# A change to a kernel

A Trainium2 kernel in raw Bass. Each change is traced through the code before it is run; then its result is given, and at the end why.

## The inputs

From the reference program:

~~~python
kernel_name = 'mk_hybrid_d2_jaxref_r8_2f08df'
~~~

The reference program's inputs, by name, type and shape:

~~~text
L0_attn_a_hidden_states: float32 [1, 1024, 256]
L0_attn_a_Wq: float32 [256, 256]
L0_attn_a_bq: float32 [256]
L0_attn_a_Wk: float32 [256, 256]
L0_attn_a_bk: float32 [256]
L0_attn_a_Wv: float32 [256, 256]
L0_attn_a_bv: float32 [256]
L0_attn_a_Wo: float32 [256, 256]
L0_attn_a_bo: float32 [256]
L0_attn_a_truth_gate: float32 [1]
L0_attn_a_balance_gate: float32 [1]
L0_attn_a_order_gate: float32 [1]
L0_attn_a_justice_gate: float32 [1]
L0_attn_a_harmony_gate: float32 [1]
L0_attn_b_Wq: float32 [256, 192]
L0_attn_b_Wk: float32 [256, 192]
L0_attn_b_Wv: float32 [256, 384]
L0_attn_b_Wa: float32 [256, 6]
L0_attn_b_Wb: float32 [256, 6]
L0_attn_b_Wg: float32 [256, 384]
L0_attn_b_Wo: float32 [384, 256]
L0_attn_b_conv_wq: float32 [192, 4]
L0_attn_b_conv_wk: float32 [192, 4]
L0_attn_b_conv_wv: float32 [384, 4]
L0_attn_b_A_log: float32 [6]
L0_attn_b_dt_bias: float32 [6]
L0_attn_b_norm_weight: float32 [64]
L0_ffn_W_up: float32 [1024, 256]
L0_ffn_W_gate: float32 [1024, 256]
L0_ffn_W_down: float32 [256, 1024]
L1_attn_a_key: float32 [2, 256, 256]
L1_attn_a_value: float32 [2, 256, 256]
L1_attn_a_Wqkv: float32 [768, 256]
L1_attn_a_Wproj: float32 [256, 256]
L1_attn_a_bproj: float32 [256]
L1_attn_b_Wqd: float32 [256, 64]
L1_attn_b_Wqu: float32 [64, 256]
L1_attn_b_Wqr: float32 [64, 1024]
L1_attn_b_Wkvd: float32 [256, 64]
L1_attn_b_Wku: float32 [64, 256]
L1_attn_b_Wvu: float32 [64, 256]
L1_attn_b_Wkr: float32 [256, 64]
L1_attn_b_Wo: float32 [256, 256]
L1_ffn_gate_w: float32 [8, 256]
L1_ffn_w_up: float32 [704, 256]
L1_ffn_w_gate: float32 [704, 256]
L1_ffn_w_down: float32 [256, 704]
L1_ffn_up_A: float32 [8, 16, 256]
L1_ffn_up_B: float32 [8, 704, 16]
L1_ffn_gate_A: float32 [8, 16, 256]
L1_ffn_gate_B: float32 [8, 704, 16]
L1_ffn_down_A: float32 [8, 16, 704]
L1_ffn_down_B: float32 [8, 256, 16]
~~~

## The kernel

This version passes the check below. Parts that the changes do not touch are left out, as marked.

~~~python
from contextlib import ExitStack
import numpy as np
import concourse.bass as bass
from concourse import mybir
F32 = mybir.dt.float32
BF16 = mybir.dt.bfloat16
U32 = mybir.dt.uint32
ALU = mybir.AluOpType
ACT = mybir.ActivationFunctionType
AX = mybir.AxisListType
P = 128
S = 1024
# ... lines 13 to 37 left out
        self.psum = self.ps("psum", [P, 8, HALF], F32)
# ... lines 39 to 55 left out
class Norm:
    PAIRS, BEHIND = NT // 2, 3
    def __init__(self, core, tag, scope, room=None):
        self.core, sem = core, lambda n: core.sem(f"{tag}_next_{n}")
# ... lines 60 to 65 left out
        core = self.core
# ... lines 67 to 76 left out
        core, two = self.core, slice(2 * p, 2 * p + 2)
# ... lines 78 to 85 left out
    def act(self, act):
        core = self.core
        def take(p):
            act.wait_ge(self.turned, p + 1)
            act.activation(core.XNT[:, :, 2 * p * P:(2 * p + 2) * P],
                           core.psum[:, p, :].rearrange("p (f n) -> p f n", f=KT), ACT.Copy).then_inc(self.taken, 1)
# ... lines 92 to 159 left out
        self.core, self.sources = core, sources
# ... lines 161 to 165 left out
        core, n = self.core, KT * DE // SLICES
# ... lines 167 to 171 left out
        self.half = core.sb("half_scales", [P, 2], F32, scope)
# ... lines 173 to 220 left out
def ternary_ffn(nc, core, tag, weights, loads):
    scale, ups, gates, downs = weights.scale, weights.ups, weights.gates, weights.downs
    X, XNT, psum = core.X, core.XNT, core.psum
# ... lines 224 to 227 left out
    with ExitStack() as tmp:
# ... lines 229 to 237 left out
        with nc.Block() as block:
# ... lines 239 to 267 left out
            def _(act):
                for half in range(NH2):
                    for k in range(KT):
                        act.activation(XP[:, 0, k, cols(half)], XNT[:, k, cols(half)], ACT.Copy).then_inc(x_high, 1)
                    for k in range(KT):
                        act.wait_ge(x_rest, half * KT + k + 1)
                        act.activation(XP[:, 1, k, cols(half)], xr[:, k, cols(half)], ACT.Copy).then_inc(x_mid, 1)
                for u in range(len(units) + 2):
# ... lines 276 to 281 left out
                    if 1 <= u <= len(units):
                        e, half = units[u - 1]
                        act.wait_ge(hid, u)
                        act.activation(HP[:, 0, e, cols(half)], h32[:, (u - 1) % 2, :], ACT.Copy).then_inc(h_high, 1)
                    if u >= 2:
                        e, half = units[u - 2]
                        act.wait_ge(h_rest, u - 1)
                        act.activation(HP[:, 1, e, cols(half)], hr[:, u % 2, :], ACT.Copy).then_inc(h_mid, 1)
# ... lines 290 to 332 left out
def attention_heads(nc, core, tag, causal, V, O, q_max, k_max, keys, queries, shift_row, exp_kw,
                    shift_dt, mask=None, head_loads=None, prep=None, rope=None, aside=None):
    psum, ident = core.psum, core.ident
# ... lines 336 to 363 left out
    with ExitStack() as tmp:
# ... lines 365 to 380 left out
        with nc.Block() as block:
# ... lines 382 to 566 left out
            def _(act):
                def keep_out(h):
# ... lines 569 to 571 left out
                    act.activation(oT[:, h % 2, :], psum[:, PVB, 0:D], ACT.Copy).then_inc(o_kept, 1)
# ... lines 573 to 611 left out
def attention16(nc, core, tag, early, wv_d, wo_d, biases, gates, pos_d, next_loads, aside=None):
    X, XNT, psum, ident = core.X, core.XNT, core.psum, core.ident
    sem = lambda n: core.sem(f"{tag}_{n}")
    wq, wk, first_loaded, _ = early
    with ExitStack() as tmp:
# ... lines 617 to 619 left out
        with ExitStack() as tmp2:
# ... lines 621 to 636 left out
            hi, r1, mid, lo = (sem(n) for n in ("high", "rest", "middle", "low"))
# ... lines 638 to 653 left out
            class Prep:
# ... lines 655 to 689 left out
                def act(act):
                    def keep_full(n, half):
                        which, f = ORDER[n] // 2, ORDER[n] % 2
                        act.wait_ge(qk_ready, NH2 * n + half + 1)
                        if n >= 2:
                            act.wait_ge(r1, n - 1)
                            act.wait_ge(hi, n - 1)
# ... lines 697 to 701 left out
                    def high(n):
                        act.wait_ge(full_done, NH2 * (n + 1))
                        act.activation(parts[:, ORDER[n], 0, :], full[:, n % 2, :], ACT.Copy).then_inc(hi, 1)
                    def middle(n):
                        act.wait_ge(r1, n + 1)
                        act.activation(parts[:, ORDER[n], 1, :], rest[:, n % 2, :], ACT.Copy).then_inc(mid, 1)
                    def keep_v(t):
                        act.wait_ge(v_ready, 2 * (t // 2) + 2)
                        act.activation(V[:, t, :, 0:HD], psum[:, 4 + t // 2, (t % 2) * D:(t % 2 + 1) * D].rearrange(
                            "p (h d) -> p h d", d=HD), ACT.Copy,
# ... lines 712 to 733 left out
                def split(eng, n):
                    eng.wait_ge(hi, n + 1)
                    if n >= 2:
                        eng.wait_ge(lo, n - 1)
# ... lines 738 to 741 left out
                def split_low(eng, n):
                    eng.wait_ge(mid, n + 1)
                    eng.tensor_tensor(parts[:, ORDER[n], 2, :], rest[:, n % 2, :], parts[:, ORDER[n], 1, :],
                                      ALU.subtract).then_inc(lo, 1)
# ... lines 746 to 775 left out
            class Stacks:
                @staticmethod
                def stack(sp, h):
# ... lines 779 to 787 left out
                    sp.wait_ge(hi, n + 1)
                    copies(QS, f, 0, ROWS_012, 3)
                    sp.wait_ge(hi, n + 2)
# ... lines 791 to 795 left out
                    sp.wait_ge(lo, n + 1)
                    copies(QS, f, 2, ROWS_0, 1)
                    sp.wait_ge(lo, n + 2)
# ... lines 799 to 821 left out
def project_out(nc, core, tag, O, wo, next_loads, tiles=KT, OT=None, xn=None):
    X, psum, ident = core.X, core.psum, core.ident
    turned, kept, ready, added = (core.sem(f"{tag}_{n}") for n in ("o_turned", "o_features", "proj", "added"))
    with ExitStack() as tmp:
        OT = core.sb("attended_features", [P, tiles, S], F32, tmp) if OT is None else OT
        norm = Norm(core, tag, tmp, xn)
        with nc.Block() as block:
# ... lines 829 to 852 left out
            def _(act):
                for n in range(NH2 * tiles):
                    half, f = n // tiles, n % tiles
                    act.wait_ge(turned, n + 1)
                    act.activation(OT[:, f, half * HALF:(half + 1) * HALF], psum[:, n % 4, :],
                                   ACT.Copy).then_inc(kept, 1)
# ... lines 859 to 866 left out
GH, GK, GV = 6, 32, 64
# ... lines 868 to 871 left out
T32, T16 = 32, 16
# ... lines 873 to 877 left out
NBT = 3
CB = GH * (S // P) // NBT
# ... lines 880 to 895 left out
def gated_delta(nc, core, tag, d, early):
    def keep_busy(pe, bank_of, n):
        for _ in range(n):
            pe.matmul(psum[:, bank_of, :], ident[:], XNT[:, 0, 0:HALF], start=True, stop=True)
    X, XNT, psum, ident = core.X, core.XNT, core.psum, core.ident
    sem = lambda n: core.sem(f"{tag}_{n}")
    with ExitStack() as tmp:
# ... lines 903 to 915 left out
        with ExitStack() as mid_scope:
# ... lines 917 to 922 left out
            outer = sbm("outer_products", [P, 2 * (T16 // 2) ** 2])
# ... lines 924 to 931 left out
            def compact_diagonals(act, pair):
                n, s = slot_of(2 * NT * pair)
                for q in range(4):
                    act.activation(AD[n][group(q), s:s + 2 * NT, :], EA[group(q), 2 * NT * pair:2 * NT * (pair + 1), group(q)],
                                   ACT.Copy).then_inc(compact[n], 1)
# ... lines 937 to 945 left out
            def diagonal(a):
                return a[:].rearrange("p (d r) -> p d r", d=2)[:, :, 0:T16 * T32].rearrange("p d (t j) -> p d t j", j=T32)
            def substitute(dve, n, steps):
                step = swept[n]
                a, t = diagonal(flat["minus_a_blocks"][n]), diagonal(flat["t_blocks"][n])
                if 0 in steps:
                    dve.wait_ge(t_eye, 16 * NG)
                    dve.wait_ge(laid[n], 1)
                for i in steps:
                    rows, cols = T16 - 1 - i, i + 1
                    prod = outer[:, 0:2 * rows * cols].rearrange("p (d t j) -> p d t j", d=2, j=cols)
                    if i:
                        dve.wait_ge(step, 2 * i)
                    dve.tensor_tensor(prod, a[:, :, i, i + 1:T16].unsqueeze(3).broadcast_to([P, 2, rows, cols]),
                                      t[:, :, i, 0:cols].unsqueeze(2).broadcast_to([P, 2, rows, cols]),
                                      ALU.mult).then_inc(step, 1)
                    dve.wait_ge(step, 2 * i + 1)
                    dve.tensor_tensor(t[:, :, i + 1:, 0:cols], t[:, :, i + 1:, 0:cols], prod,
                                      ALU.add).then_inc(step, 1)
                if T16 - 2 in steps:
                    dve.wait_ge(step, 2 * (T16 - 1))
# ... lines 967 to 977 left out
            with ExitStack() as tmp2:
# ... lines 979 to 982 left out
                with ExitStack() as tmp3:
# ... lines 984 to 998 left out
                    with nc.Block() as block:
# ... lines 1000 to 1053 left out
                        def _(act):
# ... lines 1055 to 1058 left out
                            for f in range(NF + 1):
# ... lines 1060 to 1062 left out
                                if f < NF:
                                    act.wait_ge(proj, f + 1)
                                    act.activation(Y[:, f, :], psum[:, 2 * (f % 2):2 * (f % 2) + 2, :
                                                                    ].rearrange("p a n -> p (a n)"),
                                                   ACT.Copy, scale=cw[:, f, TAPS - 1:TAPS]).then_inc(tapped, 1)
                                for t in GATES[f]:
                                    gate(t)
                                if f >= 1:
                                    for half in range(NH2):
                                        n = 2 * (f - 1) + half
                                        act.wait_ge(turned, n + 1)
                                        act.activation(YT[:, 4 * half:4 * half + 4, (f - 1) * P:f * P],
                                                       psum[:, 4 + n % 2, :].rearrange("p (t n) -> p t n", t=4),
                                                       ACT.Copy).then_inc(kept, 1)
                        @block.vector
                        def _(dve):
# ... lines 1079 to 1082 left out
                            dve.tensor_reduce(high_half[:], ident[:].rearrange("p (q a) -> p q a", a=T32)[:, :, T16:],
# ... lines 1084 to 1097 left out
                with ExitStack() as tmp3:
# ... lines 1099 to 1108 left out
                    with nc.Block() as block:
# ... lines 1110 to 1123 left out
                        def _(pe):
# ... lines 1125 to 1132 left out
                            keep_busy(pe, 7, 6)
                        @block.scalar
                        def _(act):
# ... lines 1136 to 1147 left out
                            act.activation(GT[:], psum[0:NT * GH, 2, 0:P], ACT.Copy).then_inc(gt_kept, 1)
# ... lines 1149 to 1199 left out
            with ExitStack() as tmp2:
# ... lines 1201 to 1215 left out
                with nc.Block() as block:
# ... lines 1217 to 1230 left out
                    def _(pe):
# ... lines 1232 to 1243 left out
                        def p_and_a(n):
# ... lines 1245 to 1250 left out
                            if n in (0, 2, 4):
                                keep_busy(pe, 2 + 2 * (n % 3), 1)
# ... lines 1253 to 1260 left out
                        for n in range(EACH):
                            if n == 2:
                                keep_busy(pe, 2, 1)
# ... lines 1264 to 1267 left out
                    def _(act):
                        def keep(n):
# ... lines 1270 to 1272 left out
                            act.activation(o[0:w, f, half * HALF:(half + 1) * HALF], psum[0:w, n % 2, :],
                                           ACT.Copy).then_inc(kept[0], 1)
# ... lines 1275 to 1320 left out
            TT = core.sb("t_inverse_transposed", [P, GH * NT, P], F32, mid_scope)
            nWT = core.sb("minus_w_features", [P, 2, S], F32, mid_scope)
            with ExitStack() as tmp2:
                sb2 = lambda n, shape, dt=F32: core.sb(n, shape, dt, tmp2)
                T64 = sb2("t_first_half", [P, GH * NT, P // 2])
                X32 = sb2("a_times_t", [P, NBT, CB, T32])
# ... lines 1327 to 1329 left out
                rows_placed, joined, y64_kept = ([sem(f"{n}_{b}") for b in range(NBT)] for n in
                                                 ("t_rows_placed", "other_blocks_joined", "y64_kept"))
                x_in, x_kept, y_in, w_in, w_kept = (sem(n) for n in ("x_in", "x_kept", "y_in", "w_in", "w_kept"))
                x64_in, x64_kept, y64_in = (sem(n) for n in ("x64_in", "x64_kept", "y64_in"))
                joined_first = sem("first_blocks_joined")
                W_OF = ((range(0, 4), P), (range(4, GH), QKW - P))
                chunks = lambda b: range(b * CB, (b + 1) * CB)
                blk = lambda b: slice(b * CB, (b + 1) * CB)
                bank = lambda b, i: psum[:, 2 * (b % BANKS) + i, 0:CB * T32].rearrange("p (c n) -> p c n", n=T32)
                last_half = lambda a, half: a[:, 2 * CB:].rearrange("p (h t) n -> p h t n", t=NT)[:, :, 4 * half:4 * half + 4]
                last_bank = lambda half: psum[:, 4 + half, :].rearrange("p (h t n) -> p h t n", t=4, n=P // 2)
                half_bank = lambda b: psum[:, 2 * (b % BANKS):2 * (b % BANKS) + 2, :].rearrange("p a (c n) -> p (a c) n", n=P // 2)[:, 0:CB]
                lo, hi = slice(0, P // 2), slice(P // 2, P)
                BANKS = 3
                def t_rows(q, c):
                    n, s = slot_of(c)
                    return AD[n][group(q), s, :]
                def t_columns(q, c):
                    n, s = slot_of(c)
                    return MA[n][group(q), s, :]
                X16 = lambda b: X32[:, b].rearrange("p c n -> p (c n)")
                sixteen = lambda a: a.rearrange("p (c n) -> p c n", n=T16)
                def keep_x16(act, b):
                    act.wait_ge(x16_in, b + 1)
                    act.activation(X16(b)[:, 0:CB * T16], psum[:, 2 * b, 0:CB * T16], ACT.Copy).then_inc(x16_kept, 1)
                def add_y16(dve, b):
                    n, s = slot_of(b * CB)
                    dve.wait_ge(y16_in, b + 1)
                    o = AD[n][:, s:s + CB, 0:T16]
                    dve.scalar_tensor_tensor(o, sixteen(psum[:, 2 * b + 1, 0:CB * T16]), high_half[:, 0:1], o,
                                             ALU.mult, ALU.add).then_inc(t32_done, 1)
                def place_rows(copy, b, **kw):
                    n, s = slot_of(b * CB)
                    for q in (0, 1):
                        copy(T64[group(q), blk(b), group(q)], AD[n][group(q), s:s + CB, :], **kw).then_inc(rows_placed[b], 1)
                def place_columns(copy, b, **kw):
                    n, s = slot_of(b * CB)
                    for q in range(4):
                        copy(TT[group(q), blk(b), group(q)], MA[n][group(q), s:s + CB, :], **kw).then_inc(columns_placed, 1)
                def join_first(copy, b, **kw):
                    copy(T64[group(1), blk(b), group(0)], bank(b, 0)[group(1)], **kw).then_inc(joined_first, 1)
                def join(copy, b, **kw):
                    for q in (0, 2):
                        copy(TT[group(q), blk(b), group(q + 1)], bank(b, 1)[group(q)], **kw).then_inc(joined[b], 1)
                with nc.Block() as block:
                    @block.tensor
                    def _(pe):
                        def w_features(f, half):
                            for b in (range(2), (2,))[f]:
                                pe.wait_ge(y64_kept[b], half + 1 if f else 1)
                                pe.wait_ge(joined[b], 2)
                                pe.wait_ge(columns_placed, 4 * b + 4)
                            if f:
                                pe.wait_ge(w_kept, half + 1)
                            for j in range(4):
                                t = 4 * half + j
                                for h in W_OF[f][0]:
                                    last = pe.matmul(psum[32 * (h % 4):32 * (h % 4) + 32, 6 + half, j * P:(j + 1) * P],
                                                     KBE[:, t, h, :], TT[:, h * NT + t, :], start=True, stop=True)
                            last.then_inc(w_in, 1)
                        def x16(b):
                            pe.wait_ge(t_turned[slot_of(b * CB)[0]], 1)
                            for i, c in enumerate(chunks(b)):
                                for q in range(4):
                                    last = pe.matmul(psum[group(q), 2 * b, i * T16:(i + 1) * T16], EA[group(q), c, group(q)],
                                                     t_rows(q, c)[:, 0:T16], start=True, stop=True)
                            last.then_inc(x16_in, 1)
                        def y16(b):
                            pe.wait_ge(t_turned[slot_of(b * CB)[0]], 2)
                            pe.wait_ge(x16_kept, b + 1)
                            for i, c in enumerate(chunks(b)):
                                for q in range(4):
                                    last = pe.matmul(psum[group(q), 2 * b + 1, i * T16:(i + 1) * T16], t_columns(q, c),
                                                     X16(b)[group(q), i * T16:(i + 1) * T16], start=True, stop=True)
                            last.then_inc(y16_in, 1)
                        def x32(b):
                            pe.wait_ge(t32_done, b + 1)
                            for i, c in enumerate(chunks(b)):
                                for q in (0, 2):
                                    last = pe.matmul(bank(b, 0)[group(q + 1), i], EA[group(q), c, group(q + 1)],
                                                     t_rows(q, c), start=True, stop=True)
                            last.then_inc(x_in, 1)
                        def y32(b):
                            pe.wait_ge(x_kept, 2 * (b + 1))
                            pe.wait_ge(t_turned[slot_of(b * CB)[0]], 3)
                            for i, c in enumerate(chunks(b)):
                                pe.matmul(bank(b, 0)[group(1), i], t_columns(1, c), X32[group(1), b, i],
                                          start=True, stop=True)
                            for i, c in enumerate(chunks(b)):
                                for q in (1, 3):
                                    last = pe.matmul(bank(b, 1)[group(q - 1), i], X32[group(q), b, i],
                                                     t_columns(q, c), start=True, stop=True)
                            last.then_inc(y_in, 1)
                        def x64_waits(b):
# ... lines 1424 to 1430 stand in the diff
                            if i == CB - 1:
                                last.then_inc(x64_in, 1)
                        def x64_last(half, i):
                            c = 2 * CB + NT * (i // 4) + 4 * half + i % 4
                            last = pe.matmul(last_bank(half)[hi, i // 4, i % 4], EA[lo, c, hi], T64[lo, c],
                                             start=True, stop=True)
                            if i == CB // 2 - 1:
                                last.then_inc(x64_in, 1)
                        def y64_waits(b):
                            pe.wait_ge(x64_kept, b + 1)
                            pe.wait_ge(columns_placed, 4 * min(b, 2) + 4)
                        def y64(b, i):
                            c = b * CB + i
                            last = pe.matmul(half_bank(b)[lo, i], T64[hi, c], TT[hi, c, hi], start=True, stop=True)
                            if i == CB - 1:
                                last.then_inc(y64_in, 1)
                        def y64_last(half, i):
                            c = 2 * CB + NT * (i // 4) + 4 * half + i % 4
                            last = pe.matmul(last_bank(half)[lo, i // 4, i % 4], T64[hi, c], TT[hi, c, hi],
                                             start=True, stop=True)
                            if i == CB // 2 - 1:
                                last.then_inc(y64_in, 1)
                        pe.wait_ge(swept[0], T16)
                        keep_busy(pe, 6, kept_busy)
# ... lines 1455 to 1466 stand in the diff
                            x64(1, i)
                            y64(0, i)
                        x32(2)
                        y64_waits(1)
                        for i in range(CB):
                            y64(1, i)
                        y32(2)
# ... lines 1474 to 1488 stand in the diff
                    @block.scalar
                    def _(act):
                        def keep_w(f, half):
                            w = W_OF[f][1]
                            act.wait_ge(w_in, NH2 * f + half + 1)
                            act.activation(nWT[0:w, f, half * HALF:(half + 1) * HALF], psum[0:w, 6 + half, :],
                                           ACT.Copy, scale=-1.0).then_inc(w_kept, 1)
                        def keep_x32(b):
                            act.wait_ge(x_in, b + 1)
                            for q in (1, 3):
                                act.activation(X32[group(q), b], bank(b, 0)[group(q)], ACT.Copy).then_inc(x_kept, 1)
                        def keep_x64(b):
                            act.wait_ge(x64_in, b + 1)
                            act.activation(T64[hi, blk(b)], half_bank(b)[hi], ACT.Copy).then_inc(x64_kept, 1)
                        copy = dict(func=ACT.Copy)
                        compact_diagonals(act, 2)
                        for o in (T64[group(0), :, group(1)], TT[group(1), :, group(0)], TT[group(3), :, group(2)],
                                  TT[hi, :, lo]):
                            rows, _, n = o.shape
                            act.activation(o, core.ones_sq[P - rows:, 0:n].unsqueeze(1).broadcast_to([rows, GH * NT, n]),
                                           ACT.Copy, scale=0.0).then_inc(zeroed, 1)
                        for b in range(2):
                            keep_x16(act, b)
                        for b in range(2):
                            act.wait_ge(t32_done, b + 1)
                            place_rows(act.activation, b, **copy)
                            keep_x32(b)
                        for b in range(2):
                            act.wait_ge(y_in, b + 1)
                            join_first(act.activation, b, **copy)
# ... lines 1519 to 1529 stand in the diff
                        keep_w(0, 0)
                        keep_w(0, 1)
                        for half in range(2):
                            act.wait_ge(x64_in, 3 + half)
                            act.activation(last_half(T64, half)[hi], last_bank(half)[hi], ACT.Copy).then_inc(x64_kept, 1)
                        for half in range(NH2):
                            keep_w(1, half)
                    @block.vector
                    def _(dve):
                        lay_a_blocks(dve, 0)
                        substitute(dve, 0, range(T16 - 1))
# ... lines 1541 to 1553 stand in the diff
                            place_columns(dve.tensor_copy, b)
                        add_y16(dve, 2)
                        dve.wait_ge(t32_done, 3)
# ... lines 1557 to 1564 stand in the diff
                            dve.wait_ge(y64_in, 3 + half)
                            dve.tensor_copy(last_half(TT[:, :, hi], half)[lo], last_bank(half)[lo]).then_inc(y64_kept[2], 1)
            O = core.sb("delta_out", [P, NT, VWD], F32, mid_scope)
            wo = core.sb("delta_wo", [P, 3, D], F32, mid_scope)
            with ExitStack() as tmp2:
                sb2 = lambda n, shape, dt=F32: core.sb(n, shape, dt, tmp2)
                St = sb2("state", [P, 2, GV])
                SD = EA.rearrange("p c n -> p (c n)")[:, 0:16 * GV].rearrange("p (a f h n) -> p a f h n", a=2, f=2, h=4)
                own = sb2("own_block", [P, 4, GV])
                U = sb2("u", [P, 2, VWD])
                spare = EA.rearrange("p c n -> p (c n)")[:, 16 * GV:]
                sq = spare[:, 0:2 * VWD].rearrange("p (a n) -> p a n", a=2)
                ms, rr = (spare[:, a:a + NT * GH].rearrange("p (t h) -> p t h", h=GH)
                          for a in (2 * VWD, 2 * VWD + NT * GH))
                squared, summed, ms_done, rooted, rr_done, scaled = (sem(n) for n in (
                    "o_squared", "o_square_sums", "o_mean_squares", "o_rms", "o_inverse_rms", "o_normed"))
                s0, u_in, u_kept, s_in, s_done, o_in, o_kept = (sem(n) for n in
                    ("state_zeroed", "u_in", "u_kept", "s_in", "s_done", "o_in", "o_kept"))
                blocked, own_in = sem("state_blocked"), sem("own_loaded")
                WID = ((P, 4), (QKW - P, 2))
                with nc.Block() as block:
                    @block.sync
                    def _(sp):
                        sp.dma_start(own[:].rearrange("p a n -> p (a n)"), d["own"]).then_inc(own_in, 16)
                        sp.dma_start(wo[:], d["wo"].rearrange("(k p) n -> p k n", p=P)).then_inc(wload, 16)
                        sp.wait_ge(wload, 16)
                    @block.tensor
                    def _(pe):
                        def by_state(o, lhsT, t):
                            for f, (w, nh) in enumerate(WID):
                                last = pe.matmul(o[:, f * 4 * GV:(f * 4 + nh) * GV], lhsT[0:w, f, t * P:(t + 1) * P],
                                                 SD[0:w, t % 2, f, 0:nh, :].rearrange("p a n -> p (a n)"),
                                                 start=False, stop=(f == 1), skip_group_check=True)
                            return last
                        def u_from_v(t):
                            if t >= 2:
                                pe.wait_ge(u_kept, t - 1)
                            for h in range(GH):
                                pe.matmul(psum[:, t % 2, h * GV:(h + 1) * GV], TT[:, h * NT + t, :], BV[:, t, h, :],
                                          start=(h == 0), stop=False, skip_group_check=True)
                        u_from_v(0)
                        keep_busy(pe, 7, 1)
                        for t in range(NT):
                            pe.wait_ge(blocked, 2 * t + 2)
                            by_state(psum[:, t % 2, 0:VWD], nWT, t).then_inc(u_in, 1)
                            if t + 1 < NT:
                                u_from_v(t + 1)
                            pe.wait_ge(u_kept, t + 1)
                            for h in range(GH):
                                rows = slice(32 * (h % 4), 32 * (h % 4) + 32)
                                last = pe.matmul(psum[rows, 4 + t % 2, (h // 4) * GV:(h // 4 + 1) * GV], KD[:, t, h, :],
                                                 U[:, t % 2, h * GV:(h + 1) * GV], start=True, stop=True)
                            last.then_inc(s_in, 1)
                            if t >= 2:
                                pe.wait_ge(o_kept, t - 1)
                            for h in range(GH):
                                pe.matmul(psum[:, 2 + t % 2, h * GV:(h + 1) * GV], PT[:, h * NT + t, :],
                                          U[:, t % 2, h * GV:(h + 1) * GV], start=(h == 0), stop=False,
                                          skip_group_check=True)
                            by_state(psum[:, 2 + t % 2, 0:VWD], QET, t).then_inc(o_in, 1)
                    @block.vector
                    def _(dve):
                        def mean_squares(t):
                            dve.wait_ge(squared, t + 1)
                            dve.reduce_sum(ms[:, t], sq[:, t % 2].rearrange("p (h c) -> p h c", c=GV), AX.X).then_inc(summed, 1)
                            dve.wait_ge(summed, t + 1)
                            dve.tensor_scalar(ms[:, t], ms[:, t], 1.0 / GV, RMS_EPS, ALU.mult, ALU.add).then_inc(ms_done, 1)
                        def norm_and_gate(t):
                            by_head = O[:, t].rearrange("p (h c) -> p h c", c=GV)
                            dve.wait_ge(rooted, t + 1)
                            dve.reciprocal(rr[:, t], ms[:, t]).then_inc(rr_done, 1)
                            dve.wait_ge(rr_done, t + 1)
                            dve.wait_ge(o_kept, t + 1)
                            dve.tensor_tensor(by_head, by_head, rr[:, t].unsqueeze(2).broadcast_to([P, GH, GV]),
                                              ALU.mult).then_inc(scaled, 1)
                            dve.wait_ge(scaled, t + 1)
                            dve.tensor_tensor(O[:, t], O[:, t], SG[:, t], ALU.mult)
                        dve.memset(St[:], 0.0).then_inc(s0, 1)
                        dve.memset(SD[:], 0.0).then_inc(blocked, 2)
                        dve.wait_ge(s0, 1)
# ... lines 1645 to 1673 left out
                    def _(act):
                        for t in range(NT):
# ... lines 1676 to 1679 left out
                            act.activation(O[:, t, :], psum[:, 2 + t % 2, 0:VWD], ACT.Copy).then_inc(o_kept, 1)
                            act.wait_ge(ms_done, t + 1)
                            act.activation(ms[:, t], ms[:, t], ACT.Sqrt).then_inc(rooted, 1)
            project_out(nc, core, tag, O, wo, None, tiles=3,
                        OT=PT[:].rearrange("p c n -> p (c n)")[:, 0:3 * S].rearrange("p (f n) -> p f n", f=3),
                        xn=TT[:].rearrange("p c n -> p (c n)")[:, 0:NT * D].rearrange("p (t n) -> p t n", t=NT))
NX = 8
RANK = 16
TOPK = 2
# ... lines 1689 to 1718 left out
def routed_ffn(nc, core, tag, w, router_loaded, loaded, all_loaded, next_loads, out_dram=None):
    X, XNT, psum, ident = core.X, core.XNT, core.psum, core.ident
    sem = lambda n: core.sem(f"{tag}_{n}")
    with ExitStack() as tmp:
        sb = lambda n, shape, dt=F32: core.sb(n, shape, dt, tmp)
        MASK = sb("expert_mask", [P, TOPK, S])
        CB = sb("weight_rows", [P, TOPK, S])
# ... lines 1726 to 1728 left out
        with ExitStack() as tmp2:
# ... lines 1730 to 1755 left out
            with nc.Block() as block:
# ... lines 1757 to 1831 left out
                def _(act):
# ... lines 1833 to 1835 left out
                    for o in (MASK, CB):
                        for k in range(TOPK):
                            for half in range(NH2):
                                act.wait_ge(turned, n + 1)
                                act.activation(o[:, k, half * HALF:(half + 1) * HALF], psum[:, 4 + n % 2, :],
                                               ACT.Copy).then_inc(kept, 1)
# ... lines 1842 to 1848 left out
                def _(dve):
# ... lines 1850 to 1895 left out
                    for i, (p, k) in enumerate(steps):
                        half, f = pairs[p]
                        dve.wait_ge(up_in, 2 * i + 2)
                        for rows, _, cols in tiles(p):
                            last = dve.tensor_tensor(gc[rows, i % 2, :], psum[rows, 2 * (p % BUF) + 1, :], CB[rows, k, cols],
# ... lines 1901 to 1985 left out
def latent_attention(nc, core, tag, d, early, next_loads):
    X, XNT, psum, ident = core.X, core.XNT, core.psum, core.ident
# ... lines 1988 to 1990 left out
    with ExitStack() as tmp:
# ... lines 1992 to 1994 left out
        with ExitStack() as tmpA:
# ... lines 1996 to 2028 left out
            class Prep:
# ... lines 2030 to 2073 left out
                def act(act):
                    for half in range(NH2):
                        act.wait_ge(l_in, half + 1)
                        act.activation(L[:, cols(half)], psum[:, half, :], ACT.Copy).then_inc(l_out, 1)
                    for half in range(NH2):
                        act.wait_ge(kr_cs, half + 1)
                        act.activation(moved[:, half, :], t[RD:, half, :], ACT.Copy).then_inc(kr_moved, 1)
# ... lines 2081 to 2083 left out
                    for b in range(2):
                        act.activation(Kb[0:RD, b, :], K[0:RD, 0, :], ACT.Copy).then_inc(kr_copied, 1)
                @staticmethod
                def keep_plain(act, u):
                    out, _, f = PLAIN[u]
                    for half in range(NH2):
                        act.wait_ge(f_in, 4 * (u // 2) + 2 * half + u % 2 + 1)
                        act.activation(out[:, f, cols(half)], psum[:, 2 * (u % 2) + half, :], ACT.Copy).then_inc(f_kept, 1)
                @staticmethod
                def act_last(act, move_rope):
                    act.activation(K[0:RD, 1, :], K[0:RD, 0, :], ACT.Copy).then_inc(kr_copied, 1)
# ... lines 2095 to 2097 left out
                    for b in range(4):
                        act.wait_ge(v_in, 2 * b + 2)
                        act.activation(V[:, 2 * b:2 * b + 2, :, 0:HD], psum[:, b, :].rearrange(
                            "p (a h d) -> p a h d", a=2, d=HD), ACT.Copy).then_inc(v_kept, 1)
# ... lines 2102 to 2146 left out
            class Rope:
# ... lines 2148 to 2165 left out
                def act(act, h, half):
# ... lines 2167 to 2169 left out
                    act.activation(moved[:, i % 3, :], t[RD:, i % 3, :], ACT.Copy).then_inc(shifted, 1)
# ... lines 2171 to 2253 left out
        core = Core(nc, ctx)
# ... lines 2255 to 2340 left out
~~~

## The check

Each version is built for the chip and then run in the instruction-level simulator with its race detector on. The run must end, and the outputs must be finite and agree with the reference within bounds. A version can fail by a data race, a semaphore race, a deadlock, NaN or inf, wrong values, a read of memory that it has not written, or a refusal by the build. The simulator fills memory that was never written with NaN and refuses most reads of bytes that still belong to an earlier tile. The race detector takes semaphore waits and drains, with what follows from them, as order. Queue order serves between TensorE's matmuls and transposes, except in the row-tile case below; on another engine it does not order a compute instruction's write after an earlier compute instruction's read, whatever the distance. It also counts as data races, when nothing orders them, two engines on one PSUM bank and 32-partition quadrant, reads included; two matmuls from different row tiles of one tiling mode into one bank and quadrant; and two Pool instructions in which different Q7 cores both read or both write the same 16 partitions, the cores being counted from each operand's start partition. A wait on an engine's compute instruction covers its earlier compute instructions. Most reads of SBUF or PSUM bytes last written under another tensor's name are refused, padding included.

## Change 1, to the kernel above

~~~diff
--- before.py
+++ after.py
@@ -1424,7 +1424,8 @@
                             pe.wait_ge(zeroed, 4)
                             pe.wait_ge(rows_placed[b], 2)
                             pe.wait_ge(joined_first, b + 1)
-                            pe.wait_ge(joined[b], 2)
+                            if b < 2:
+                                pe.wait_ge(joined[b], 2)
                         def x64(b, i):
                             c = b * CB + i
                             last = pe.matmul(half_bank(b)[hi, i], EA[lo, c, hi], T64[lo, c], start=True, stop=True)
@@ -1455,12 +1456,15 @@
                         for stage in (x16, y16, x32, y32):
                             for b in range(2):
                                 stage(b)
-                                keep_busy(pe, 6, 2 if stage in (x16, y16) else 1)
+                                if b == 1 or stage in (x16, y16):
+                                    keep_busy(pe, 6, 1)
                         x16(2)
+                        keep_busy(pe, 6, 1)
                         x64_waits(0)
                         for i in range(CB):
                             x64(0, i)
                         y16(2)
+                        keep_busy(pe, 6, 1)
                         x64_waits(1)
                         y64_waits(0)
                         for i in range(CB):
@@ -1474,15 +1478,15 @@
                         w_features(0, 0)
                         w_features(0, 1)
                         x64_waits(2)
-                        for i in range(CB // 2):
-                            x64_last(0, i)
-                        y64_waits(2)
-                        for i in range(CB // 2):
-                            x64_last(1, i)
-                            y64_last(0, i)
-                        y64_waits(3)
-                        for i in range(CB // 2):
-                            y64_last(1, i)
+                        for half in range(2):
+                            if half:
+                                pe.wait_ge(joined[2], 2)
+                            for i in range(CB // 2):
+                                x64_last(half, i)
+                        for half in range(2):
+                            y64_waits(2 + half)
+                            for i in range(CB // 2):
+                                y64_last(half, i)
                         for half in range(NH2):
                             w_features(1, half)
                         keep_busy(pe, 0, kept_busy // 2)
@@ -1519,11 +1523,9 @@
                             join(act.activation, b, **copy)
                         keep_x16(act, 2)
                         keep_x64(0)
-                        keep_x64(1)
-                        act.wait_ge(y64_in, 1)
-                        act.activation(TT[lo, blk(0), hi], half_bank(0)[lo], ACT.Copy).then_inc(y64_kept[0], 1)
                         act.wait_ge(t32_done, 3)
                         place_rows(act.activation, 2, **copy)
+                        keep_x64(1)
                         keep_x32(2)
                         act.wait_ge(y_in, 3)
                         join_first(act.activation, 2, **copy)
@@ -1541,13 +1543,13 @@
                         turn_t_blocks(dve, 0)
                         dve.wait_ge(compact[1], 4)
                         lay_a_blocks(dve, 1)
-                        substitute(dve, 1, range(0, 6))
+                        substitute(dve, 1, range(0, 4))
                         add_y16(dve, 0)
-                        substitute(dve, 1, range(6, 11))
+                        substitute(dve, 1, range(4, 8))
                         add_y16(dve, 1)
                         dve.wait_ge(t32_done, 2)
                         turn_rows(dve, 0)
-                        substitute(dve, 1, range(11, T16 - 1))
+                        substitute(dve, 1, range(8, T16 - 1))
                         turn_t_blocks(dve, 1)
                         dve.wait_ge(t_turned[0], 3)
                         for b in range(2):
@@ -1557,8 +1559,9 @@
                         turn_rows(dve, 1)
                         dve.wait_ge(t_turned[1], 3)
                         place_columns(dve.tensor_copy, 2)
-                        dve.wait_ge(y64_in, 2)
-                        dve.tensor_copy(TT[lo, blk(1), hi], half_bank(1)[lo]).then_inc(y64_kept[1], 1)
+                        for b in range(2):
+                            dve.wait_ge(y64_in, b + 1)
+                            dve.tensor_copy(TT[lo, blk(b), hi], half_bank(b)[lo]).then_inc(y64_kept[b], 1)
                         dve.wait_ge(y_in, 3)
                         join(dve.tensor_copy, 2)
                         for half in range(2):
~~~

### Trace

1. The hunks in order.
- H1: `x64_waits(b)` waits on `joined[b]` only for b < 2.
- H2: fewer `keep_busy(pe, 6, ...)` between the stages, and one new call after `x16(2)` and one after `y16(2)` (bank 6).
- H3: both `x64_last` halves run before both `y64_last` halves, with `pe.wait_ge(joined[2], 2)` before half 1 (banks 4 and 5).
- H4: ACT loses the `y64_kept[0]` copy, and `keep_x64(1)` moves behind `place_rows(2)`.
- H5: `substitute(dve, 1, ...)` is cut at 4 and 8 instead of 6 and 11.
- H6: DVE makes both `TT[lo, blk(b), hi]` copies, b = 0 and 1.

2. Geometry. CB = 6*8/3 = 16. `bank(b, i)` is bank 2b+i, holding 16*32 = 512 fp32. `half_bank(b)` spans banks 2b and 2b+1. `last_bank(half)` is bank 4+half, 8 chunks of 64 columns. `hi` is quadrants 2 and 3, `lo` is 0 and 1.

3. H1: does `x64_last(0, i)` touch anything that `join(2)` still reads? It writes bank 4, quadrants 2 and 3. `join` reads `bank(b, 1)[group(q)]` for q = 0, 2, so bank 5, quadrants 0 and 2. The banks differ. The earlier users of bank 4 are these:
- `keep_x16(2)`, which `y16(2)` awaits through `x16_kept` 3.
- `keep_x32(2)`, quadrants 1 and 3, which `y32(2)` awaits through `x_kept` 6.
- `join_first(2)`, quadrant 1, which `joined_first` 3 covers.

The Trainium skill's PSUM page has engines collide per bank and 32-partition quadrant, so bank 5 being read by DVE does no harm here.

4. The operands of `x64_last(0)` are `EA[lo, c, hi]` and `T64[lo, c]`. `T64[lo]` is made up of the diagonals (`rows_placed[2]` 2), the lower block (`joined_first` 3) and the zeroed block (`zeroed` 4). `join` writes only `TT`. Nothing that the dropped wait covered is read.

5. H3, half 1: `x64_last(1, i)` writes bank 5, quadrants 2 and 3; `join(2)` reads quadrant 2 there. `pe.wait_ge(joined[2], 2)` stands before the first of these matmuls, and `join` gives exactly two increments. Row tiles: `y32(2)` wrote bank 5 quadrant 2 from rows `group(3)`, and `x64_last` works from `lo`; the semaphore chain y_in, join, joined puts a wait between them.

6. H3, y part. `y64_waits(2)` waits for `x64_kept` 3 and `columns_placed` 12. `y64_last(0)` writes bank 4 quadrants 0 and 1, whose last reader, `join_first(2)`, is covered. `TT[hi, c, hi]` needs diagonals 2 and 3 (12 placements), `TT[group(2), .., group(3)]` (joined[2]) and `TT[group(3), :, group(2)]` (zeroed). `y64_last(1)` waits for `x64_kept` 4 and writes bank 5 `lo`, where `join(2)` read quadrant 0, again behind joined[2]. While ACT reads bank 4 `hi`, PE may write bank 5 `hi`; while ACT reads bank 5 `hi`, PE may write bank 4 `lo`. Neither pair shares a bank and quadrant.

Counts: `x64_in` becomes 3 and 4 in half order, as ACT's `3 + half` expects. `y64_in` likewise becomes 3 and 4 for DVE.

7. H2: removing `keep_busy` could matter only if it gave order. `x32(0)` and `x32(1)` write banks 0 and 2; `y32(0)` writes banks 0 and 1 and `y32(1)` banks 2 and 3. `y32(0)` writes bank 0 quadrant 1 from row group 1 after `x32(0)` wrote it from row group 0; `pe.wait_ge(x_kept, 2 * (b + 1))` orders that through ACT. `y32(0)` on bank 1 after `y16(0)` is ordered by `t32_done` through `x32`. The new calls write bank 6 before `w_features(0, 0)`, and no engine reads bank 6 in this block before `keep_w`. Both use all 128 rows, hence the same row tile, and `start=True` overwrites.

8. H4: does ACT stall for ever? PE runs x64(0), y16(2), then x64(1) with y64(0), x32(2), `y64_waits(1)`, y64(1), y32(2). ACT: `keep_x64(0)` needs x64_in 1, then `t32_done` 3, which DVE's `add_y16(2)` gives after y16_in 3. PE issues y16(2) before anything that needs the new ACT position. Then `keep_x64(1)` needs x64_in 2, which needs x64_kept 1 and `columns_placed` 4; DVE places columns 0 and 1 before `add_y16(2)`. `y64_waits(1)` needs x64_kept 2, now available after t32_done 3. `keep_x32(2)` follows x_in 3, and PE passes x32(2) on t32_done 3 alone. No cycle appears.

9. H6: DVE waits y64_in 1, then 2, then y_in 3. y64_in 2 needs x64_kept 2 (ACT) and `columns_placed` 8, both upstream. `y32(2)` needs `t_turned[1]` 3, which DVE awaits before these copies. `w_features(0, *)` needs y64_kept[0] and [1], given by DVE before it waits for y_in 3, and y32(2) precedes `w_features` on PE. ACT's `keep_w(0, 0)` comes after `join_first(2)`, whose y_in 3 does not depend on it. The loop closes cleanly.

10. H6, memory. DVE reads banks 0 to 3, quadrants 0 and 1. At that time ACT reads banks 2 and 3 in quadrants 2 and 3, and PE writes banks 4 to 7; the later write to bank 0 is `keep_busy(pe, 0, ...)` behind `w_features(1, *)`, which follows DVE's y64_kept[2]. `TT[lo, blk(b), hi]` is disjoint from ACT's zeroed `TT[hi, :, lo]` and from `TT[group(0), .., group(1)]`. Its reader waits for `y64_kept[b]` 1. Each semaphore y64_kept[0] and [1] now has one increment, from one engine. `tensor_copy` from PSUM to SBUF is legal for DVE.

11. H5: ranges 0-3, 4-7 and 8-14 cover all 15 steps once. `0 in steps` holds only in the first, `T16 - 2` = 14 only in the last. Each step i waits for `swept[1]` at 2i and 2i+1, so `outer` is reused behind a wait wherever the cut falls. `add_y16(0)` waits y16_in 1, which depends on t_turned[0] and ACT's `keep_x16`, not on the second substitution; ACT needs nothing from it there either. It works on slot 0 and the substitution on slot 1, as `t_turned[slot_of(b * CB)[0]]` with the indices 0 and 1 suggests. The bodies of `slot_of` and `turn_rows` are left out.

12. Weighing: the riskiest new access is `x64_last(0, i)` into bank 4 while DVE may still be in `join(2)`. It is closed by `bank(b, 1)` being bank 5, and for half 1 by `pe.wait_ge(joined[2], 2)`. The reordered waits form no cycle and all counts match. The forecast is that the version passes.

Verdict before the run: it passes the check (chance of passing: 92 in 100).

### Result

The version passed the check.

## Why change 1 passed

A near version failed with a data race:

~~~text
PsumBankConflict: PSUM bank conflict (core 0): PE WRITE(psum) and the earlier Activation READ(psum) both use PSUM bank 1, partitions 64-95, and nothing orders them: the earlier instruction is Activation instruction #405 and engine PE is only synchronized with Activation instructions through #403.
Prior Instruction I-7803 : ACT Activation out=[dt.float32@t_inverse_transposed_234_set+393312:[[6144, 32], [128, 16], [1, 32]]] in=[dt.float32@psum_set+262656:[[4096, 32], [1, 512]], 0, 1, 0] func=ActivationFunctionType.Copy  update:S[gd_other_blocks_joined_0_247]++1
[cut]
~~~

From that version to this one:

~~~diff
--- before.py
+++ after.py
@@ -1425,4 +1425,6 @@
                             pe.wait_ge(rows_placed[b], 2)
                             pe.wait_ge(joined_first, b + 1)
+                            if b < 2:
+                                pe.wait_ge(joined[b], 2)
                         def x64(b, i):
                             c = b * CB + i
@@ -1438,5 +1440,4 @@
                         def y64_waits(b):
                             pe.wait_ge(x64_kept, b + 1)
-                            pe.wait_ge(joined[min(b, 2)], 2)
                             pe.wait_ge(columns_placed, 4 * min(b, 2) + 4)
                         def y64(b, i):
@@ -1479,4 +1480,6 @@
                         x64_waits(2)
                         for half in range(2):
+                            if half:
+                                pe.wait_ge(joined[2], 2)
                             for i in range(CB // 2):
                                 x64_last(half, i)
~~~

The place that could most easily break is `x64(0, i)`. It writes `half_bank(0)[hi]`, so banks 0 and 1 in quadrants 2 and 3, while ACT's `join` for b = 0 could, without a wait, still read `bank(0, 1)[group(2)]`, which is bank 1, partitions 64-95.

The message names that read. Its input offset 262656 is 64·4096 + 512, so partition 64, bank 1. It increments `gd_other_blocks_joined_0`, and its output lies in `t_inverse_transposed`. The writer is likely `x64(0, i)`; the message says only PE. The near version's `x64_waits` had no `joined` wait. It waited on `joined[min(b, 2)]` first in `y64_waits`, and PE reaches that after `x64(0, i)`. `joined_first` 1 covers earlier ACT work but not these two joins, and PE was synchronized only through #403.

Here `if b < 2: pe.wait_ge(joined[b], 2)` stands before `x64`. For b = 2, half 0 writes bank 4, which `join` does not read, and `pe.wait_ge(joined[2], 2)` precedes half 1, which writes bank 5. Dropping the wait from `y64_waits` is then harmless, because `y64` follows on the same queue.

The deciding rule, in the message and the Trainium skill's PSUM page: two engines may not use one bank and quadrant at once, reads included.

On a chip. No chip run of this version is shown, and a pass in the simulator leaves that open.

The trace in hindsight. The forecast was right. Steps 3 and 5 decided it for b = 2: bank 4 against bank 5, and the wait before half 1. For b below 2, step 1 only noted the kept wait; no step traced `x64(0, i)` against ACT's `join` in bank 1, the pair that failed nearby. Step 12 named bank 4 as the riskiest place instead.

Step 10 is false in "PE writes banks 4 to 7". After `y64_in` 1, while DVE copies banks 0 and 1, `y64(1, i)` can write banks 2 and 3 in quadrants 0 and 1. Those banks differ from the ones being copied, and DVE reads them only after `y64_in` 2, so the conclusion stands.

Step 11's view of the slots leaned on the left-out `slot_of`; the pass settles that doubt for the simulator.

To carry over. When a wait is narrowed or moved between stages that reuse PSUM, list for each bank and quadrant the last reader on another engine, and check that the wait covering it still stands before the first matmul that writes there, not only before a later stage.
